# A change to a kernel

A Trainium2 kernel in raw Bass. Each change is traced through the code before it is run; then its result is given, and at the end why.

## The inputs

From the reference program:

~~~python
kernel_name = 'mk_macaron_d1_jaxref_r8_000ea0'
~~~

The reference program's inputs, by name, type and shape:

~~~text
L0_attn_x: float32 [4, 1024, 256]
L0_attn_Wq: float32 [256, 256]
L0_attn_bq: float32 [256]
L0_attn_Wk: float32 [256, 256]
L0_attn_bk: float32 [256]
L0_attn_Wv: float32 [256, 256]
L0_attn_bv: float32 [256]
L0_attn_Wo: float32 [256, 256]
L0_attn_bo: float32 [256]
L0_ffn_W1: float32 [1024, 256]
L0_ffn_W2: float32 [256, 1024]
L0_ffn_W3: float32 [1024, 256]
~~~

## The kernel

This version passes the check below. Parts that the changes do not touch are left out, as marked.

~~~python
from contextlib import ExitStack
import numpy as np
import concourse.bass as bass
from concourse import mybir
F32 = mybir.dt.float32
F32R = mybir.dt.float32r
I32 = mybir.dt.int32
ALU = mybir.AluOpType
ACT = mybir.ActivationFunctionType
AX = mybir.AxisListType
P = 128
B, S, D = 4, 1024, 256
HID = 1024
NH = 16
DH = D // NH
TOK = B * S
CH = 512
NC = TOK // CH
TPC = CH // P
KD = D // P
NHT = HID // P
EPS = 1e-5
QUADS = B * NH // 4
NB = S // P
NEG = -1e38
SCALE = float(DH) ** -0.5
def later(value):
    return not isinstance(value, int) or value > 0
def build_program(nc, x, w1t, w3t, w2t, wqkvo, bqk, bvo, cos_t, sin_t, hadamard, identity, causal, out):
    with ExitStack() as ctx:
        def sb(name, shape, dt=F32, scope=ctx):
            return scope.enter_context(nc.sbuf_tensor(name, shape, dt))
        def sem(name):
            return ctx.enter_context(nc.semaphore(name))
        dve_passed, pool_passed = sem("dve_passed"), sem("pool_passed")
        qk_d = nc.dram_tensor("qk_scratch", [2, 2, NC, D, CH], F32, kind="Internal").ap()
        v_d = nc.dram_tensor("v_scratch", [TOK, NH * 32], F32, kind="Internal").ap()
        x1_d = nc.dram_tensor("x1_scratch", [TOK, D], F32, kind="Internal").ap()
        att_d = nc.dram_tensor("att_scratch", [NC, D, CH], F32, kind="Internal").ap()
        rec_d = nc.dram_tensor("rec_scratch", [QUADS, 4, S], F32, kind="Internal").ap()
        head_d = nc.dram_tensor("head_scratch", [2, 2, S], F32, kind="Internal").ap()
# ... lines 42 to 54 left out
        ps = ctx.enter_context(nc.psum_tensor("ps", [P, 8, CH], F32))
        GATE, LIN, YB, TB = (0, 1), (2, 3), 4, 6
# ... lines 57 to 65 left out
        def ln_buffers(b, t):
            b.stats, b.mv = sb(f"stats{t}", [P, TPC, 6]), sb(f"mv{t}", [P, TPC, 2])
            b.rstd, b.veps, b.newt = sb(f"rstd{t}", [P, TPC]), sb(f"veps{t}", [P, TPC]), sb(f"newt{t}", [P, TPC])
            b.bits = sb(f"bits{t}", [P, TPC], I32)
# ... lines 70 to 117 left out
        def pe_transpose(pe, src, done, bank=TB):
# ... lines 119 to 122 left out
        def pe_up(pe, f, n, hts, banks_free=None):
            for ht in hts:
                g, r = n * NHT + ht, ht % 2
                if ht == 0:
                    pe.wait_ge(xh_ready, KD * n + KD)
                    pe.wait_ge(xl_ready, KD * n + KD)
                    if banks_free is not None and later(banks_free[1]):
                        pe.wait_ge(*banks_free)
                for w_h, w_l, bank, freed, done in ((w1_h, w1_l, GATE[r], silu_ready, gate_ready),
# ... lines 132 to 140 left out
        def pe_down(pe, f, n, tiles):
            for j in tiles:
                dst = ps[:, YB + j // 2, (j % 2) * D:(j % 2 + 1) * D]
                if j % 2 == 0 and later(2 * n - 1 + j // 2):
                    pe.wait_ge(xo_ready, 2 * n - 1 + j // 2)
                for ht in range(NHT):
# ... lines 147 to 154 left out
        def act_x_high(act, dst, n, transposed, done, bank=TB):
            for k in range(KD):
                act.wait_ge(transposed, KD * n + k + 1)
                act.activation(dst[:, k, :], ps[:, bank + k, :], ACT.Identity).then_inc(done, 1)
# ... lines 159 to 164 left out
        def act_hidden_high(act, f, n, ht):
            g, r = n * NHT + ht, ht % 2
            act.wait_ge(hid_ready, g + 1)
            if ht == 0 and later(TPC * n):
                act.wait_ge(y_ready, TPC * n)
            act.activation(f.hh[:, ht, :], f.hid[:, r, :], ACT.Identity).then_inc(hh_ready, 1)
# ... lines 171 to 177 left out
        def dve_x_low(dve, dst, high, n, high_done, done, bank=TB):
# ... lines 179 to 199 left out
        def dve_keep_residual(dve, f, n):
            if later(2 * n):
                dve.wait_ge(xo_ready, 2 * n)
            dve.tensor_copy(f.xres[:], f.xin[:]).then_inc(xres_ready, 1)
# ... lines 204 to 209 left out
        def rows(dram, c):
            return dram[bass.ts(c, CH), :].rearrange("(j p) d -> p j d", p=P)
# ... lines 212 to 228 left out
        NPJ = 2 * KD
        PIECE_BANK = (GATE[0], LIN[0], GATE[1], LIN[1])
# ... lines 231 to 247 left out
            qb = sb("qb", [P, 2, CH], F32, scope)
            swap = sb("swap", [P, 2, CH], F32, scope)
            qcos = sb("qcos", [P, 2, CH], F32, scope)
            rope = sb("rope", [P, 2, CH], F32, scope)
            rope_h, rope_l = sb("rope_h", [P, NPJ, CH], F32R, scope), sb("rope_l", [P, NPJ, CH], F32R, scope)
        q_loaded = [sem(f"q_loaded{a}") for a in range(3)]
        k_loaded = [sem(f"k_loaded{a}") for a in range(3)]
        vq_loaded = [sem(f"vq_loaded{a}") for a in range(3)]
        causal_loaded = sem("causal_loaded")
        clear_ready, ones_made, head_rows_stored = sem("clear_ready"), sem("ones_made"), sem("head_rows_stored")
        score_ready, max_ready, row_max_ready = sem("score_ready"), sem("max_ready"), sem("row_max_ready")
        negmax_loaded = [sem(f"negmax_loaded{r}") for r in range(2)]
        keyed_ready, prob_ready, masked_ready = sem("keyed_ready"), sem("prob_ready"), sem("masked_ready")
        pv_ready, att_ready, att_stored = sem("pv_ready"), sem("att_ready"), sem("att_stored")
        sums_loaded, rec_ready, rec_stored = sem("sums_loaded"), sem("rec_ready"), sem("rec_stored")
        KEYED, SCORE, ATT = 0, 3, 6
        STEPS = 4 * NB
        PIECES = []
        for i in range(NB):
            w = P * (i + 1)
            if w <= CH:
                PIECES.append((i, 0, w, max(w, 256), True))
            else:
                first = 384 if w == 640 else CH
                PIECES.append((i, 0, first, first, False))
                PIECES.append((i, first, w - first, max(w - first, 256), True))
        NP = len(PIECES)
        PER_HEAD = NP + 1
        ORDER = []
        for h in range(4):
            for k in range(NP):
                ORDER.append(("piece", h, k))
                if h and k == 2:
                    ORDER.append(("turn", h - 1, 0))
        ORDER.append(("turn", 3, 0))
        NO = len(ORDER)
        SHARE = (8, 8, 7, 7, 7, 6, 6, 3)
        STEP_PIECES = [(2 if S - (k // 4) * P > CH else 1) for k in range(STEPS)]
        PIECE_AT = [sum(STEP_PIECES[:k]) for k in range(STEPS + 1)]
        NK = PIECE_AT[STEPS]
        TURN_AT = [ORDER.index(("turn", h, 0)) for h in range(4)]
        qst, kst, vq = [None] * 3, [None] * 3, [None] * 3
        with ExitStack() as scope:
            def queries(a):
                qst[a] = [sb(f"qst{a}{g}", [P, S], F32R, scope) for g in range(2)]
            def keys(a):
                kst[a] = [sb(f"kst{a}{h}", [P, S], F32R, scope) for h in range(4)]
            def value_rows(a):
                vq[a] = sb(f"vq{a}", [P, NB, 4, 32], F32, scope)
            queries(1), keys(1), value_rows(1), value_rows(2)
            queries(0), keys(0), value_rows(0)
            queries(2), keys(2)
            prob = sb("prob", [P, 8, S], F32, scope)
        rec_loaded, att_loaded, bias_ready, norm_ready = sem("rec_loaded"), sem("att_loaded"), sem("bias_ready"), sem("norm_ready")
        ah_ready, al_ready, wo_ready, x2_ready = sem("ah_ready"), sem("al_ready"), sem("wo_ready"), sem("x2_ready")
        with ExitStack() as scope:
            input_buffers(f3, scope, 3)
            attn = sb("attn", [P, KD, CH], F32, scope)
            inv = sb("inv", [P, KD, CH], F32, scope)
            ah, al = sb("ah", [P, KD, CH], F32R, scope), sb("al", [P, KD, CH], F32R, scope)
            ffn_buffers(f3, scope, 3)
            def load_residual(sp, c):
                if later(c):
                    sp.wait_ge(xres_ready, NC + c)
                    sp.wait_ge(xn_ready, NC + c)
                sp.dma_start(f3.xin[:], rows(x1_d, c)).then_inc(xin_loaded, 16)
            def load_attention(sp, c):
                b, half = c // 2, c % 2
                if later(c):
                    sp.wait_ge(al_ready, KD * c)
                for k in range(KD):
                    sp.dma_start(attn[:, k, :], att_d[c, k * P:(k + 1) * P, :]).then_inc(att_loaded, 16)
                    sp.dma_start(inv[:, k, :],
                                 rec_d[bass.ds(4 * b + 2 * k, 2), :, bass.ts(half, CH)].rearrange("q h t -> (q h) t")
                                 .unsqueeze(1).broadcast_to([8, DH, CH])).then_inc(rec_loaded, 16)
            def project_attention(pe, c, bank=TB):
                pe.wait_ge(ah_ready, KD * c + KD)
                pe.wait_ge(al_ready, KD * c + KD)
                for j in range(TPC):
                    dst, cols = ps[:, bank + j // 2, (j % 2) * D:(j % 2 + 1) * D], slice(j * P, (j + 1) * P)
                    for k in range(KD):
                        pe.matmul(dst, ah[:, k, cols], wp_h[:, 3, k, :], start=(k == 0), stop=False)
                        pe.matmul(dst, ah[:, k, cols], wp_l[:, 3, k, :], start=False, stop=False)
                        ins = pe.matmul(dst, al[:, k, cols], wp_h[:, 3, k, :], start=False, stop=(k == KD - 1))
                    ins.then_inc(wo_ready, 1)
            def transpose_x2(pe, c, bank=TB):
                pe.wait_ge(xn_ready, NC + c + 1)
                pe_transpose(pe, f3.xn, xT_ready, bank)
            def act_split(act, c):
                for k in range(KD):
                    act.wait_ge(norm_ready, KD * c + k + 1)
                    if k == 0 and later(TPC * c):
                        act.wait_ge(wo_ready, TPC * c)
                    act.activation(ah[:, k, :], attn[:, k, :], ACT.Identity).then_inc(ah_ready, 1)
            def normalise(dve, c):
                dve.wait_ge(att_loaded, 16 * KD * (c + 1))
                dve.wait_ge(rec_loaded, 16 * KD * (c + 1))
                for k in range(KD):
                    dve.tensor_tensor(attn[:, k, :], attn[:, k, :], inv[:, k, :], ALU.mult).then_inc(norm_ready, 1)
            def attention_out(dve, c, bank=TB):
                for j in range(TPC):
                    dve.wait_ge(wo_ready, TPC * c + (j // 2) * 2 + 2)
                    dve.wait_ge(bias_ready, TPC * c + j + 1)
                    dve.tensor_tensor(f3.xin[:, j, :], ps[:, bank + j // 2, (j % 2) * D:(j % 2 + 1) * D],
                                      f3.xin[:, j, :], ALU.add).then_inc(x2_ready, 1)
                dve.wait_ge(x2_ready, TPC * c + TPC)
                ln_stats(dve, f3.xin, f3, NC + c, stats_ready, var_ready, seed_ready)
            def scale_x2(dve, c):
                dve.wait_ge(xT_ready, KD * (NC + c))
                ln_scale(dve, f3.xn, f3.xin, f3, NC + c, rstd_ready, xn_ready)
# ... lines 358 to 362 left out
            def add_bias(pool, c):
                pool.wait_ge(xin_loaded, 16 * (NC + c + 1))
                for j in range(TPC):
                    pool.tensor_tensor(f3.xin[:, j, :], f3.xin[:, j, :], bvo_s[:, 1, :], ALU.add).then_inc(bias_ready, 1)
            def store_rec(sp, q):
                sp.wait_ge(rec_ready, q + 1)
                sp.dma_start(rec_d[q, :, :].rearrange("h (p n) -> (h p) n", n=32), rec[:])\
                  .then_inc(rec_stored, 16)
            def reciprocal(dve, q):
                dve.wait_ge(sums_loaded, 16 * 8 * (q + 1))
                if later(q):
                    dve.wait_ge(rec_stored, 16 * q)
                dve.reciprocal(rec[:], sums[:]).then_inc(rec_ready, 1)
            def clear_keys(pool, a, heads=range(4)):
                for h in heads:
                    if 4 * a + h:
                        pool.wait_ge(clear_ready, 4 * a + h)
                    pool.memset(kst[a][h][:].bitcast(F32), 0.0).then_inc(clear_ready, 1)
            def load_head_rows(sp, a):
                if a == 0:
                    sp.wait_ge(head_rows_stored, 16 * 4)
                sp.wait_ge(clear_ready, 4 * (a + 1))
                for h in range(4):
                    sp.dma_start(kst[a][h][96:98, :].bitcast(F32), head_d[h % 2]).then_inc(k_loaded[a], 16)
            def load_quad(sp, q, a):
                b, u = q // 4, q % 4
                if later(q - 2):
                    sp.wait_ge(pv_ready, NB * (q - 2))
                for part, row in ((0, 0), (1, 32), (0, 64)):
                    for g in range(2):
                        sp.dma_start(qst[a][g][row:row + 32, :].bitcast(F32).rearrange("r (u t) -> r u t", u=2),
                                     qk_d[part, 0, bass.ds(2 * b, 2), bass.ds(64 * u + 32 * g, 32), :]
                                     .rearrange("u r t -> r u t")).then_inc(q_loaded[a], 16)
                for part, row in ((0, 0), (0, 32), (1, 64)):
                    for h in range(4):
                        r = row + DH * (h % 2)
                        sp.dma_start(kst[a][h][r:r + DH, :].bitcast(F32).rearrange("r (u t) -> r u t", u=2),
                                     qk_d[part, 1, bass.ds(2 * b, 2), bass.ds(64 * u + DH * h, DH), :]
                                     .rearrange("u r t -> r u t")).then_inc(k_loaded[a], 16)
                sp.dma_start(vq[a][:].rearrange("p n h d -> p n (h d)"),
                             v_d[bass.ts(b, S), bass.ts(u, P)].rearrange("(n p) f -> p n f", p=P))\
                  .then_inc(vq_loaded[a], 16)
            def load_negmax(sp, q, a):
                for h in range(4):
                    sp.wait_ge(max_ready, NO * q + TURN_AT[h] + 1)
                    sp.dma_start(qst[a][h // 2][96 + h % 2:97 + h % 2, :].bitcast(F32),
                                 negmax[:, h % 2, :].bitcast(F32)).then_inc(negmax_loaded[h % 2], 16)
            def pe_first_pass(pe, q, a, j, n):
                kind, h, k = ORDER[n]
                s, bank = NO * q + n, SCORE + (NO * a + n) % 3
                if n == 0:
                    pe.wait_ge(q_loaded[a], 16 * 6 * (j + 1))
                    pe.wait_ge(k_loaded[a], 16 * (12 * (j + 1) + 4))
                if later(s - 2):
                    pe.wait_ge(max_ready, s - 2)
                if kind == "piece":
                    i, t0, _, cols, _ = PIECES[k]
                    pe.matmul(ps[:, bank, 0:cols], qst[a][h // 2][0:96, i * P:(i + 1) * P],
                              kst[a][h][0:96, t0:t0 + cols], start=True, stop=True).then_inc(score_ready, 1)
                else:
                    pe.wait_ge(row_max_ready, 4 * q + h + 1)
                    pe.transpose(ps[0:NB, bank, 0:P], part_max[:, h % 2, 0:NB], ident[:]).then_inc(score_ready, 1)
            def dve_first_pass(dve, q, a, n):
                kind, h, k = ORDER[n]
                ring = (NO * a + n) % 3
                s, bank, m = NO * q + n, SCORE + ring, part_max[:, h % 2, :]
                dve.wait_ge(score_ready, s + 1)
                if kind == "turn":
                    if later(2 * q + h // 2):
                        dve.wait_ge(negmax_loaded[h % 2], 16 * (2 * q + h // 2))
                    dve.tensor_scalar(negmax[:, h % 2, :], ps[0:NB, bank, 0:P], -1.0, None, ALU.mult)\
                       .then_inc(max_ready, 1)
                    return
                i, _, keys, _, diagonal = PIECES[k]
                to = m[:, i:i + 1] if i < 4 or not diagonal else m[:, 4 + i:5 + i]
                if diagonal:
                    dve.sem_inc(dve_passed)
                    dve.tensor_tensor_reduce(junk[:, ring, 0:keys], ps[:, bank, 0:keys], causal_s[:, CH - keys:CH],
                                             1.0, -3e38, ALU.add, ALU.max, to).then_inc(max_ready, 1)
                else:
                    dve.tensor_reduce(to, ps[:, bank, 0:keys], AX.X, ALU.max).then_inc(max_ready, 1)
                if k == NP - 1:
                    dve.wait_ge(max_ready, s + 1)
                    dve.tensor_tensor(m[:, 4:8], m[:, 4:8], m[:, 8:12], ALU.max).then_inc(row_max_ready, 1)
            with nc.Block() as block:
                @block.sync
                def _(sp):
# ... lines 450 to 459 left out
                    def store_projections(c):
                        for j in range(NPJ):
                            m = NPJ * c + j
                            which, e = j // KD, j % KD
                            sp.wait_ge(rope_h_ready, m + 1)
                            sp.dma_start(qk_d[0, which, c, e * P:(e + 1) * P, :], rope_h[:, j, :].bitcast(F32))\
                              .then_inc(rope_h_stored[j], 16)
                            sp.wait_ge(rope_l_ready, m + 1)
                            sp.dma_start(qk_d[1, which, c, e * P:(e + 1) * P, :], rope_l[:, j, :].bitcast(F32))\
                              .then_inc(rope_l_stored[j], 16)
                        sp.wait_ge(v_kept, TPC * c + TPC)
                        sp.dma_start(rows(v_d, c), vaug[:].rearrange("p j h d -> p j (h d)")).then_inc(v_stored, 16)
                    def store_x1(c):
                        sp.wait_ge(xo_ready, 2 * c + 2)
                        sp.dma_start(rows(x1_d, c), f1.xo[:]).then_inc(xo_stored, 16)
                    load_x(0)
                    sp.dma_start(w1_raw[:], w1t.rearrange("(k p) h -> p k h", p=P)).then_inc(w1_loaded, 16)
                    sp.dma_start(w3_raw[:], w3t.rearrange("(k p) h -> p k h", p=P)).then_inc(w3_loaded, 16)
                    sp.dma_start(ident[:], identity).then_inc(ident_loaded, 16)
                    sp.dma_start(fa[:], w2t.rearrange("(c p) d -> p c d", p=P)).then_inc(w2_loaded, 16)
                    sp.dma_start(had_raw[:], hadamard).then_inc(had_loaded, 16)
                    sp.dma_start(wp_raw[:], wqkvo.rearrange("w (k p) e -> p w k e", p=P)).then_inc(wp_loaded, 16)
                    sp.dma_start(bqk_s[:], bqk).then_inc(bias_loaded, 16)
                    sp.dma_start(bvo_s[:], bvo).then_inc(bias_loaded, 16)
                    sp.dma_start(causal_s[:], causal).then_inc(causal_loaded, 16)
                    sp.wait_ge(ones_made, 2)
                    ones, zeros = (junk[r:r + 1, 0:2, :].rearrange("r b n -> r (b n)") for r in range(2))
                    for h in range(2):
                        for r in range(2):
                            sp.dma_start(head_d[h, r:r + 1], ones if r == h else zeros).then_inc(head_rows_stored, 16)
                    load_x(1)
                    store_x1(0)
                    def steady(c):
                        load_x(c + 1)
                        load_tables(c - 1)
                        store_projections(c - 1)
                        store_x1(c)
                    steady(1)
                    with sp.Fori(2, NC - 1) as c:
                        steady(c)
                    load_tables(NC - 2)
                    store_projections(NC - 2)
                    store_x1(NC - 1)
                    load_tables(NC - 1)
                    for j in range(NPJ):
                        sp.wait_ge(rope_h_stored[j], 16 * (NC - 1))
                        sp.wait_ge(rope_l_stored[j], 16 * (NC - 1))
                    sp.wait_ge(v_stored, 16 * (NC - 1))
                    for a in range(2):
                        load_head_rows(sp, a)
                        load_quad(sp, a, a)
                    store_projections(NC - 1)
                    load_negmax(sp, 0, 0)
                    for j in range(NPJ):
                        sp.wait_ge(rope_h_stored[j], 16 * NC)
                        sp.wait_ge(rope_l_stored[j], 16 * NC)
                    sp.wait_ge(v_stored, 16 * NC)
                    sp.wait_ge(xo_stored, 16 * NC)
                @block.tensor
                def _(pe):
                    def transpose_x(c):
                        pe.wait_ge(xn_ready, c + 1)
                        if later(TPC * (c - 1)):
                            pe.wait_ge(v_kept, TPC * (c - 1))
                        pe_transpose(pe, f1.xn, xT_ready)
                    def transpose_x1(c):
                        pe.wait_ge(x1n_ready, c + 1)
                        pe_transpose(pe, x1n, x1T_ready)
                    def project(c, silu_before, hid_before):
                        pe.wait_ge(x1h_ready, KD * c + KD)
                        pe.wait_ge(x1l_ready, KD * c + KD)
                        for j in range(NPJ):
                            which, e = j // KD, j % KD
                            bank, cols = PIECE_BANK[j], slice(e * P, (e + 1) * P)
                            if j % 2 == 0:
                                pe.wait_ge(silu_ready, silu_before - 1 + j // 2)
                            else:
                                pe.wait_ge(hid_ready, hid_before - 1 + j // 2)
                            for k in range(KD):
                                pe.matmul(ps[:, bank, :], wp_h[:, which, k, cols], x1h[:, k, :], start=(k == 0), stop=False)
                                pe.matmul(ps[:, bank, :], wp_h[:, which, k, cols], x1l[:, k, :], start=False, stop=False)
                                ins = pe.matmul(ps[:, bank, :], wp_l[:, which, k, cols], x1h[:, k, :],
                                                start=False, stop=(k == KD - 1))
                            ins.then_inc(proj_ready, 1)
                        for j in range(TPC):
                            dst, cols = ps[:, TB + j // 2, (j % 2) * D:(j % 2 + 1) * D], slice(j * P, (j + 1) * P)
                            for k in range(KD):
                                pe.matmul(dst, x1h[:, k, cols], wp_h[:, 2, k, :], start=(k == 0), stop=False)
                                pe.matmul(dst, x1h[:, k, cols], wp_l[:, 2, k, :], start=False, stop=False)
                                ins = pe.matmul(dst, x1l[:, k, cols], wp_h[:, 2, k, :], start=False, stop=(k == KD - 1))
                            ins.then_inc(v_ready, 1)
# ... lines 551 to 556 left out
                            pe.matmul(dst, had[:], w2x_l[:, c, :], start=False, stop=True).then_inc(w2_ps_ready, 1)
                    pe.wait_ge(ident_loaded, 16)
                    transpose_x(0)
                    pe.wait_ge(w13_h_ready, 2)
                    pe.wait_ge(w13_l_ready, 2)
                    pe_up(pe, f1, 0, range(5))
                    transform_w2()
                    pe_up(pe, f1, 0, range(5, NHT))
                    pe.wait_ge(w2_h_ready, 1)
                    pe.wait_ge(w2_l_ready, 1)
                    pe_down(pe, f1, 0, (0, 1))
                    transpose_x(1)
                    pe_down(pe, f1, 0, (2, 3))
                    def steady(c):
                        pe_up(pe, f1, c, range(6), banks_free=(qb_ready, NPJ * (c - 1)))
                        transpose_x1(c - 1)
                        pe_up(pe, f1, c, (6, 7))
                        project(c - 1, NHT * c + NHT, NHT * c + NHT)
                    def down(c):
                        pe_down(pe, f1, c, (0, 1, 2))
                        transpose_x(c + 1)
                        pe_down(pe, f1, c, (3,))
                    pe.wait_ge(wp_h_ready, 1)
                    pe.wait_ge(wp_l_ready, 1)
                    steady(1)
                    down(1)
                    with pe.Fori(2, NC - 1) as c:
                        steady(c)
                        down(c)
                    steady(NC - 1)
                    pe_down(pe, f1, NC - 1, range(TPC))
                    pe.wait_ge(v_kept, TPC * (NC - 1))
                    transpose_x1(NC - 1)
                    pe.wait_ge(qb_ready, NPJ * (NC - 1))
                    project(NC - 1, NHT * NC, NHT * NC)
                    pe.wait_ge(qb_ready, NPJ * NC)
                    for n in range(NO):
                        pe_first_pass(pe, 0, 0, 0, n)
                @block.scalar
                def _(act):
                    def biased(c, j):
                        m, r = NPJ * c + j, j % 2
                        act.wait_ge(proj_ready, m + 1)
                        if later(m - 1):
                            act.wait_ge(swap_ready, m - 1)
                            act.wait_ge(cos_ready, m - 1)
                        act.activation(qb[:, r, :], ps[:, PIECE_BANK[j], :], ACT.Identity,
                                       bias=bqk_s[:, j // KD, j % KD:j % KD + 1]).then_inc(qb_ready, 1)
                    def rope_high(c, j):
                        m, r = NPJ * c + j, j % 2
                        act.wait_ge(rope_ready, m + 1)
                        if later(16 * c):
                            act.wait_ge(rope_h_stored[j], 16 * c)
                        act.activation(rope_h[:, j, :], rope[:, r, :], ACT.Identity).then_inc(rope_h_ready, 1)
                    def projections(c):
                        biased(c, 0)
                        for j in range(1, NPJ):
                            biased(c, j)
                            rope_high(c, j - 1)
                        rope_high(c, NPJ - 1)
                    for high, raw, loaded in ((w1_h, w1_raw, w1_loaded), (w3_h, w3_raw, w3_loaded)):
                        act.wait_ge(loaded, 16)
                        act.activation(high[:], raw[:], ACT.Identity).then_inc(w13_h_ready, 1)
                    act_x_high(act, f1.xh, 0, xT_ready, xh_ready)
                    act.wait_ge(had_loaded, 16)
                    act.activation(had[:], had_raw[:], ACT.Identity).then_inc(had_ready, 1)
                    act_up(act, f1, 0, range(4))
                    act.wait_ge(fwht_step, 6)
                    act.activation(w2x_h[:], fb[:], ACT.Identity).then_inc(w2x_h_ready, 1)
                    act_up(act, f1, 0, range(4, 7))
                    act.wait_ge(w2_ps_ready, NHT)
                    act.activation(w2_h[:], ps[:, YB:YB + 4, :].rearrange("p b (c d) -> p (b c) d", d=D), ACT.Identity,
                                   scale=0.5 / 32.0).then_inc(w2_h_ready, 1)
                    act_up(act, f1, 0, (7,))
                    act.wait_ge(wp_loaded, 16)
                    act.activation(wp_h[:], wp_raw[:], ACT.Identity).then_inc(wp_h_ready, 1)
                    act_x_high(act, f1.xh, 1, xT_ready, xh_ready)
                    act.wait_ge(bias_loaded, 32)
                    def steady(c):
                        act_up(act, f1, c, range(6))
                        act_x_high(act, x1h, c - 1, x1T_ready, x1h_ready)
                        act_up(act, f1, c, (6, 7))
                        projections(c - 1)
                    steady(1)
                    act_x_high(act, f1.xh, 2, xT_ready, xh_ready)
                    with act.Fori(2, NC - 1) as c:
                        steady(c)
                        act_x_high(act, f1.xh, c + 1, xT_ready, xh_ready)
                    steady(NC - 1)
                    act_x_high(act, x1h, NC - 1, x1T_ready, x1h_ready)
                    projections(NC - 1)
                @block.vector
                def _(dve):
                    def norm_in(c):
                        dve.wait_ge(xin_loaded, 16 * c + 16)
                        ln_stats(dve, f1.xin, f1, c, stats_ready, var_ready, seed_ready)
                    def scale_in(c):
                        if later(KD * c):
                            dve.wait_ge(xT_ready, KD * c)
                        ln_scale(dve, f1.xn, f1.xin, f1, c, rstd_ready, xn_ready)
                    def norm_mid(c):
                        dve.wait_ge(xo_ready, 2 * c + 2)
                        ln_stats(dve, f1.xo, mid, c, mid_stats, mid_var, mid_seed)
                    def scale_mid(c):
                        if later(KD * c):
                            dve.wait_ge(x1T_ready, KD * c)
                        ln_scale(dve, x1n, f1.xo, mid, c, mid_rstd, x1n_ready)
# ... lines 664 to 681 left out
                    def projections(c):
                        swap_rows(c, 0)
                        for j in range(1, NPJ):
                            swap_rows(c, j)
                            rotate(c, j - 1)
                        rotate(c, NPJ - 1)
                        for j in range(TPC):
                            dve.wait_ge(v_ready, TPC * c + (j // 2) * 2 + 2)
                            if j == 0 and later(16 * c):
                                dve.wait_ge(v_stored, 16 * c)
                            dve.tensor_tensor(vaug[:, j, :, 0:DH],
                                              ps[:, TB + j // 2, (j % 2) * D:(j % 2 + 1) * D].rearrange("p (h d) -> p h d", d=DH),
                                              bvo_s[:, 0, :].rearrange("p (h d) -> p h d", d=DH), ALU.add).then_inc(v_kept, 1)
                    def weights_low(n, low, high, raw):
                        dve.wait_ge(w13_h_ready, n + 1)
                        dve.tensor_tensor(low[:], raw[:], high[:].bitcast(F32), ALU.subtract).then_inc(w13_l_ready, 1)
# ... lines 698 to 731 left out
                    dve_hidden(dve, f1, 0, (7,))
                    dve.memset(vaug[:], 1.0).then_inc(ones_ready, 1)
                    dve.wait_ge(ones_ready, 1)
                    dve.wait_ge(bias_loaded, 32)
                    dve_x_low(dve, f1.xl, f1.xh, 1, xh_ready, xl_ready)
                    dve_residual(dve, f1, 0, 0)
                    dve_keep_residual(dve, f1, 1)
                    norm_mid(0)
                    def steady(c, last):
                        dve_hidden(dve, f1, c, range(2))
                        scale_mid(c - 1)
                        dve_hidden(dve, f1, c, (2,))
                        if not last:
                            norm_in(c + 1)
                        dve_hidden(dve, f1, c, (3,))
                        if not last:
                            scale_in(c + 1)
                        dve_hidden(dve, f1, c, (4, 5))
                        dve_x_low(dve, x1l, x1h, c - 1, x1h_ready, x1l_ready)
                        dve_hidden(dve, f1, c, (6, 7))
                        projections(c - 1)
                        if not last:
                            dve_x_low(dve, f1.xl, f1.xh, c + 1, xh_ready, xl_ready)
                        dve_residual(dve, f1, c, 16 * c)
                        if not last:
                            dve_keep_residual(dve, f1, c + 1)
                        norm_mid(c)
                    steady(1, False)
                    with dve.Fori(2, NC - 1) as c:
                        steady(c, False)
                    steady(NC - 1, True)
                    scale_mid(NC - 1)
                    dve_x_low(dve, x1l, x1h, NC - 1, x1h_ready, x1l_ready)
                    projections(NC - 1)
                    dve.wait_ge(causal_loaded, 16)
                    dve.wait_ge(head_rows_stored, 16 * 4)
                    for n in range(NO):
                        dve_first_pass(dve, 0, 0, n)
                @block.gpsimd
                def _(pool):
                    def times_cos(c, j):
                        m, r = NPJ * c + j, j % 2
                        if j == 0:
                            pool.wait_ge(table_loaded, 32 * c + 32)
                        pool.wait_ge(qb_ready, m + 1)
                        if later(m - 1):
                            pool.wait_ge(rope_ready, m - 1)
                        pool.tensor_tensor(qcos[:, r, :], qb[:, r, :], cos_s[:], ALU.mult).then_inc(cos_ready, 1)
                    def rope_low(c, j):
                        m, r = NPJ * c + j, j % 2
                        pool.wait_ge(rope_h_ready, m + 1)
                        if later(16 * c):
                            pool.wait_ge(rope_l_stored[j], 16 * c)
                        pool.tensor_tensor(rope_l[:, j, :], rope[:, r, :], rope_h[:, j, :].bitcast(F32), ALU.subtract)\
                            .then_inc(rope_l_ready, 1)
                    def projections(c):
                        times_cos(c, 0)
                        for j in range(1, NPJ):
                            times_cos(c, j)
                            rope_low(c, j - 1)
                        rope_low(c, NPJ - 1)
                    ln_rstd(pool, f1, 0, seed_ready, newton_step, rstd_ready)
                    pool_hidden_low(pool, f1, 0, range(4))
                    ln_rstd(pool, f1, 1, seed_ready, newton_step, rstd_ready)
                    pool_hidden_low(pool, f1, 0, range(4, NHT))
                    pool.wait_ge(wp_h_ready, 1)
                    pool.tensor_tensor(wp_l[:], wp_raw[:], wp_h[:].bitcast(F32), ALU.subtract).then_inc(wp_l_ready, 1)
                    ln_rstd(pool, mid, 0, mid_seed, mid_newton, mid_rstd)
                    def steady(c, last):
                        pool_hidden_low(pool, f1, c, range(3))
                        if not last:
                            ln_rstd(pool, f1, c + 1, seed_ready, newton_step, rstd_ready)
                        pool_hidden_low(pool, f1, c, range(3, NHT))
                        projections(c - 1)
                        if last:
                            pool.wait_ge(xo_ready, 2 * NC)
                            clear_keys(pool, 0, (0, 1))
                            pool.wait_ge(clear_ready, 2)
                        ln_rstd(pool, mid, c, mid_seed, mid_newton, mid_rstd)
                    steady(1, False)
                    with pool.Fori(2, NC - 1) as c:
                        steady(c, False)
                    steady(NC - 1, True)
                    clear_keys(pool, 0, (2, 3))
                    clear_keys(pool, 1)
                    pool.wait_ge(clear_ready, 4 * 2)
                    projections(NC - 1)
            with nc.Block() as block:
                @block.sync
                def _(sp):
                    def store_att(q, half):
                        b, u = q // 4, q % 4
                        sp.wait_ge(att_ready, 2 * q + half + 1)
                        for h in range(4):
                            sp.dma_start(att_d[2 * b + half, bass.ds(64 * u + DH * h, DH), :],
                                         att[32 * h:32 * h + DH, half, :]).then_inc(att_stored, 16)
                            sp.dma_start(sums[32 * h + 16 * half:32 * h + 16 * half + 16, :],
                                         att[32 * h + DH:32 * h + DH + 1, half, :]).then_inc(sums_loaded, 16)
                    load_head_rows(sp, 2)
                    def slot(q, a, last=0):
                        if last < 1:
                            load_quad(sp, q + 2, (a + 2) % 3)
                        if last < 2:
                            load_negmax(sp, q + 1, (a + 1) % 3)
                        if last == 2:
                            sp.wait_ge(pv_ready, NB * q)
                            load_attention(sp, 0)
                            load_residual(sp, 0)
                        if later(q):
                            store_rec(sp, q - 1)
                        store_att(q, 0)
                        store_att(q, 1)
                    for q in range(3):
                        slot(q, q)
                    with sp.Fori(1, QUADS // 3 - 1) as j:
                        for a in range(3):
                            slot(3 * j + a, a)
                    slot(QUADS - 4, 0)
                    slot(QUADS - 3, 1)
                    slot(QUADS - 2, 2, last=1)
                    slot(QUADS - 1, 0, last=2)
                @block.tensor
                def _(pe):
                    def keyed(q, a, i, h, b):
                        if i == 0 and b == 0:
                            pe.wait_ge(negmax_loaded[h % 2], 16 * (2 * q + h // 2 + 1))
                        w = S - i * P
                        rows_used = 97 + h % 2
                        lhs = kst[a][h][0:rows_used, i * P:(i + 1) * P]
                        n = STEP_PIECES[4 * i + h]
                        at = PIECE_AT[4 * i + h] + b
                        if later(NK * q + at - 2):
                            pe.wait_ge(prob_ready, NK * q + at - 2)
                        cols = w // n
                        s0 = i * P + b * cols
                        if cols < 256:
                            s0, cols = S - 256, 256
                        pe.matmul(ps[:, KEYED + at % 3, 0:cols], lhs, qst[a][h // 2][0:rows_used, s0:s0 + cols],
                                  start=True, stop=True).then_inc(keyed_ready, 1)
                    def values(q, a, j, i, halves):
                        if i == 0 and 0 in halves:
                            pe.wait_ge(vq_loaded[a], 16 * (j + 1))
                        pe.wait_ge(prob_ready, NK * q + PIECE_AT[4 * i + 4])
                        pe.wait_ge(masked_ready, STEPS * q + 4 * i + 4)
                        for half in halves:
                            if half * CH + CH <= i * P:
                                continue
                            if i == 0 and later(2 * q - 1 + half):
                                pe.wait_ge(att_ready, 2 * q - 1 + half)
                            first = max(i * P, half * CH)
                            for h in range(4):
                                ins = pe.matmul(ps[32 * h:32 * h + 32, ATT + half, first - half * CH:CH],
                                                vq[a][:, i, h, :],
                                                prob[:, 4 * (i % 2) + h, first - i * P:half * CH + CH - i * P],
                                                start=(i == 0), stop=(i == 4 * half + 3), tile_position=(0, 32 * h))
                        if 1 in halves:
                            ins.then_inc(pv_ready, 1)
                    def slot(q, a, j, more=True):
                        n = 0
                        for k in range(STEPS):
                            i, h = k // 4, k % 4
                            if not more and k == 4 * 3:
                                pe.wait_ge(max_ready, NO * QUADS)
                                project_attention(pe, 0, SCORE)
                            for b in range(STEP_PIECES[k]):
                                keyed(q, a, i, h, b)
                                m, pieces = h * STEP_PIECES[k] + b, 4 * STEP_PIECES[k]
                                for _ in range(SHARE[i] * (m + 1) // pieces - SHARE[i] * m // pieces if more else 0):
                                    pe_first_pass(pe, q + 1, (a + 1) % 3, j + (a + 1) // 3, n)
                                    n += 1
                            if i and h == 1:
                                values(q, a, j, i - 1, (0,))
                            if i and h == 2:
                                values(q, a, j, i - 1, (1,))
                        values(q, a, j, NB - 1, (0, 1))
                    for q in range(3):
                        slot(q, q, 0)
                    with pe.Fori(1, QUADS // 3) as j:
                        for a in range(3):
                            slot(3 * j + a, a, j)
                    slot(QUADS - 1, 0, QUADS // 3, more=False)
                    transpose_x2(pe, 0, SCORE)
                @block.scalar
                def _(act):
                    def exponential(q, i, h):
                        if h == 0 and later(NB * q + i - 1):
                            act.wait_ge(pv_ready, NB * q + i - 1)
                        w = S - i * P
                        n = STEP_PIECES[4 * i + h]
                        skip = 256 - w if w < 256 else 0
                        cols = w // n
                        for b in range(n):
                            at = PIECE_AT[4 * i + h] + b
                            act.wait_ge(keyed_ready, NK * q + at + 1)
                            act.activation(prob[:, 4 * (i % 2) + h, b * cols:(b + 1) * cols],
                                           ps[:, KEYED + at % 3, skip:skip + cols], ACT.Exp, scale=SCALE)\
                               .then_inc(prob_ready, 1)
                    def evacuate(q, half):
                        act.wait_ge(pv_ready, NB * q + 4 * half + 4)
                        if later(q):
                            act.wait_ge(att_stored, 16 * 8 * q)
                            act.wait_ge(sums_loaded, 16 * 8 * q)
                        act.activation(att[:, half, :], ps[:, ATT + half, :], ACT.Identity).then_inc(att_ready, 1)
                    def slot(q, last=False):
                        for k in range(STEPS):
                            i, h = k // 4, k % 4
                            if last and k == 4 * 2:
                                act_split(act, 0)
                            if i == 5 and h == 0:
                                evacuate(q, 0)
                            exponential(q, i, h)
                        evacuate(q, 1)
                    slot(0)
                    slot(1)
                    with act.Fori(1, QUADS // 2 - 1) as j:
                        slot(2 * j)
                        slot(2 * j + 1)
                    slot(QUADS - 2)
                    slot(QUADS - 1, last=True)
                    act_x_high(act, f3.xh, NC, xT_ready, xh_ready, SCORE)
                @block.vector
                def _(dve):
                    def slot(q, a):
                        for n in range(NO // 2):
                            dve_first_pass(dve, q + 1, (a + 1) % 3, n)
                        if later(q):
                            reciprocal(dve, q - 1)
                        for n in range(NO // 2, NO):
                            dve_first_pass(dve, q + 1, (a + 1) % 3, n)
                    for q in range(3):
                        slot(q, q)
                    with dve.Fori(1, QUADS // 3) as j:
                        for a in range(3):
                            slot(3 * j + a, a)
                    reciprocal(dve, QUADS - 2)
                    normalise(dve, 0)
                    attention_out(dve, 0, SCORE)
                    scale_x2(dve, 0)
                    dve_x_low(dve, f3.xl, f3.xh, NC, xh_ready, xl_ready, SCORE)
                @block.gpsimd
                def _(pool):
                    clear_keys(pool, 2)
                    pool.wait_ge(clear_ready, 4 * 3)
                    def mask(q, i):
                        for h in range(4):
                            pool.wait_ge(prob_ready, NK * q + PIECE_AT[4 * i + h] + 1)
                            pool.sem_inc(pool_passed)
                            block_ = prob[:, 4 * (i % 2) + h, 0:P]
                            pool.affine_select(out=block_, in_=block_, compare_op=ALU.is_ge, fill=0.0, base=0,
                                               pattern=[[1, P]], channel_multiplier=-1).then_inc(masked_ready, 1)
                    with pool.Fori(0, QUADS - 1) as q:
                        for i in range(NB):
                            mask(q, i)
                    for i in range(NB):
                        mask(QUADS - 1, i)
                        if i == 1:
                            pool_split(pool, 0)
                        if i == 2:
                            add_bias(pool, 0)
                        if i == 5:
                            ln_rstd(pool, f3, NC, seed_ready, newton_step, rstd_ready)
            with nc.Block() as block:
                @block.sync
                def _(sp):
                    def store(c):
                        sp.wait_ge(xo_ready, 2 * (NC + c) + 2)
                        sp.dma_start(rows(out, c), f3.xo[:]).then_inc(xo_stored, 16)
                    load_attention(sp, 1)
                    load_residual(sp, 1)
                    store_rec(sp, QUADS - 1)
                    sp.wait_ge(att_stored, 16 * 8 * QUADS)
                    sp.wait_ge(rec_stored, 16 * QUADS)
                    load_attention(sp, 2)
                    store(0)
                    with sp.Fori(1, NC - 2) as c:
                        load_residual(sp, c + 1)
                        load_attention(sp, c + 2)
                        store(c)
                    load_residual(sp, NC - 1)
                    store(NC - 2)
                    store(NC - 1)
                    sp.wait_ge(xo_stored, 16 * 2 * NC)
                @block.tensor
                def _(pe):
                    with pe.Fori(0, NC - 1) as c:
                        pe_up(pe, f3, NC + c, range(4))
                        project_attention(pe, c + 1)
                        pe_up(pe, f3, NC + c, range(4, NHT))
                        pe_down(pe, f3, NC + c, (0, 1))
                        transpose_x2(pe, c + 1)
                        pe_down(pe, f3, NC + c, (2, 3))
                    pe_up(pe, f3, 2 * NC - 1, range(NHT))
                    pe_down(pe, f3, 2 * NC - 1, range(TPC))
                @block.scalar
                def _(act):
                    with act.Fori(0, NC - 1) as c:
                        act_up(act, f3, NC + c, (0, 1))
                        act_split(act, c + 1)
                        act_up(act, f3, NC + c, range(2, NHT))
                        act_x_high(act, f3.xh, NC + c + 1, xT_ready, xh_ready)
                    act_up(act, f3, 2 * NC - 1, range(NHT))
                @block.vector
                def _(dve):
                    dve_keep_residual(dve, f3, NC)
                    reciprocal(dve, QUADS - 1)
                    with dve.Fori(0, NC - 1) as c:
                        n = NC + c
                        dve_hidden(dve, f3, n, (0,))
                        normalise(dve, c + 1)
                        dve_hidden(dve, f3, n, range(1, 4))
                        attention_out(dve, c + 1)
                        dve_hidden(dve, f3, n, (4, 5))
                        scale_x2(dve, c + 1)
                        dve_hidden(dve, f3, n, (6, 7))
                        dve_x_low(dve, f3.xl, f3.xh, n + 1, xh_ready, xl_ready)
                        dve_residual(dve, f3, n, 16 * n)
                        dve_keep_residual(dve, f3, n + 1)
                    dve_hidden(dve, f3, 2 * NC - 1, range(NHT))
                    dve_residual(dve, f3, 2 * NC - 1, 16 * (2 * NC - 1))
                @block.gpsimd
                def _(pool):
                    with pool.Fori(0, NC - 1) as c:
                        pool_hidden_low(pool, f3, NC + c, (0,))
                        pool_split(pool, c + 1)
                        add_bias(pool, c + 1)
                        pool_hidden_low(pool, f3, NC + c, range(1, 4))
                        ln_rstd(pool, f3, NC + c + 1, seed_ready, newton_step, rstd_ready)
                        pool_hidden_low(pool, f3, NC + c, range(4, NHT))
                    pool_hidden_low(pool, f3, 2 * NC - 1, range(NHT))
def rotary_tables():
# ... lines 1062 to 1065 left out
    return np.tile(np.cos(angle), (P // DH, 1)), np.tile(np.sin(angle) * sign, (P // DH, 1))
def hadamard_matrix(n):
    h = np.ones((1, 1), np.float32)
    while h.shape[0] < n:
        h = np.block([[h, h], [h, -h]])
    return h.astype(np.float32)
def kernel(**inputs):
# ... lines 1073 to 1089 left out
    args = [nc.dram_tensor(k, v.shape, mybir.dt.from_np(v.dtype), kind="ExternalInput").ap() for k, v in arrays.items()]
    out = nc.dram_tensor("out", (TOK, D), F32, kind="ExternalOutput").ap()
# ... lines 1092 to 1095 left out
~~~

## The check

Each version is built for the chip and then run in the instruction-level simulator with its race detector on. The run must end, and the outputs must be finite and agree with the reference within bounds. A version can fail by a data race, a semaphore race, a deadlock, NaN or inf, wrong values, a read of memory that it has not written, or a refusal by the build. The simulator fills memory that was never written with NaN and refuses most reads of bytes that still belong to an earlier tile.

## Change 1, to the kernel above

~~~diff
--- before.py
+++ after.py
@@ -281,7 +281,7 @@
                     ORDER.append(("turn", h - 1, 0))
         ORDER.append(("turn", 3, 0))
         NO = len(ORDER)
-        SHARE = (8, 8, 7, 7, 7, 6, 6, 3)
+        SHARE = (8, 8, 7, 7, 7, 6, 4, 4)
         STEP_PIECES = [(2 if S - (k // 4) * P > CH else 1) for k in range(STEPS)]
         PIECE_AT = [sum(STEP_PIECES[:k]) for k in range(STEPS + 1)]
         NK = PIECE_AT[STEPS]
@@ -402,8 +402,8 @@
                 sp.dma_start(vq[a][:].rearrange("p n h d -> p n (h d)"),
                              v_d[bass.ts(b, S), bass.ts(u, P)].rearrange("(n p) f -> p n f", p=P))\
                   .then_inc(vq_loaded[a], 16)
-            def load_negmax(sp, q, a):
-                for h in range(4):
+            def load_negmax(sp, q, a, heads):
+                for h in heads:
                     sp.wait_ge(max_ready, NO * q + TURN_AT[h] + 1)
                     sp.dma_start(qst[a][h // 2][96 + h % 2:97 + h % 2, :].bitcast(F32),
                                  negmax[:, h % 2, :].bitcast(F32)).then_inc(negmax_loaded[h % 2], 16)
@@ -509,7 +509,7 @@
                         load_head_rows(sp, a)
                         load_quad(sp, a, a)
                     store_projections(NC - 1)
-                    load_negmax(sp, 0, 0)
+                    load_negmax(sp, 0, 0, range(3))
                     for j in range(NPJ):
                         sp.wait_ge(rope_h_stored[j], 16 * NC)
                         sp.wait_ge(rope_l_stored[j], 16 * NC)
@@ -590,7 +590,7 @@
                     pe.wait_ge(qb_ready, NPJ * (NC - 1))
                     project(NC - 1, NHT * NC, NHT * NC)
                     pe.wait_ge(qb_ready, NPJ * NC)
-                    for n in range(NO):
+                    for n in range(NO - 1):
                         pe_first_pass(pe, 0, 0, 0, n)
                 @block.scalar
                 def _(act):
@@ -765,7 +765,7 @@
                     projections(NC - 1)
                     dve.wait_ge(causal_loaded, 16)
                     dve.wait_ge(head_rows_stored, 16 * 4)
-                    for n in range(NO):
+                    for n in range(NO - 1):
                         dve_first_pass(dve, 0, 0, n)
                 @block.gpsimd
                 def _(pool):
@@ -829,10 +829,11 @@
                                          att[32 * h + DH:32 * h + DH + 1, half, :]).then_inc(sums_loaded, 16)
                     load_head_rows(sp, 2)
                     def slot(q, a, last=0):
+                        load_negmax(sp, q, a, (3,))
                         if last < 1:
                             load_quad(sp, q + 2, (a + 2) % 3)
                         if last < 2:
-                            load_negmax(sp, q + 1, (a + 1) % 3)
+                            load_negmax(sp, q + 1, (a + 1) % 3, range(3))
                         if last == 2:
                             sp.wait_ge(pv_ready, NB * q)
                             load_attention(sp, 0)
@@ -895,6 +896,8 @@
                                 project_attention(pe, 0, SCORE)
                             for b in range(STEP_PIECES[k]):
                                 keyed(q, a, i, h, b)
+                                if k == 0 and b == STEP_PIECES[0] - 1:
+                                    pe_first_pass(pe, q, a, j, NO - 1)
                                 m, pieces = h * STEP_PIECES[k] + b, 4 * STEP_PIECES[k]
                                 for _ in range(SHARE[i] * (m + 1) // pieces - SHARE[i] * m // pieces if more else 0):
                                     pe_first_pass(pe, q + 1, (a + 1) % 3, j + (a + 1) // 3, n)
@@ -952,17 +955,19 @@
                 @block.vector
                 def _(dve):
                     def slot(q, a):
+                        dve_first_pass(dve, q, a, NO - 1)
                         for n in range(NO // 2):
                             dve_first_pass(dve, q + 1, (a + 1) % 3, n)
                         if later(q):
                             reciprocal(dve, q - 1)
-                        for n in range(NO // 2, NO):
+                        for n in range(NO // 2, NO - 1):
                             dve_first_pass(dve, q + 1, (a + 1) % 3, n)
                     for q in range(3):
                         slot(q, q)
                     with dve.Fori(1, QUADS // 3) as j:
                         for a in range(3):
                             slot(3 * j + a, a)
+                    dve_first_pass(dve, QUADS - 1, 0, NO - 1)
                     reciprocal(dve, QUADS - 2)
                     normalise(dve, 0)
                     attention_out(dve, 0, SCORE)
~~~

### Trace

1. The hunks in order.
 - `SHARE` goes from (8, 8, 7, 7, 7, 6, 6, 3) to (8, 8, 7, 7, 7, 6, 4, 4).
 - `load_negmax` takes a list of heads.
 - Block 1 sync loads `negmax` for quad 0, heads 0 to 2 only.
 - Block 1 tensor and vector run first-pass items 0 to NO-2 for quad 0.
 - Block 2 sync `slot` begins with `load_negmax(sp, q, a, (3,))`, and the q+1 call covers heads 0 to 2.
 - Block 2 tensor `slot` gains `pe_first_pass(pe, q, a, j, NO - 1)` at k == 0, last b. It touches SCORE banks 3 to 5 and `score_ready`.
 - Block 2 vector `slot` starts with item NO-1 of quad q and ends at NO-2 of quad q+1. One extra call for quad 15 is added. It touches `negmax`, `max_ready` and the SCORE banks.

2. Constants. `PIECES`: rows i = 0 to 3 give one piece each and i = 4 to 7 give two, so NP = 12. `ORDER` has 48 pieces and 4 turns, so NO = 52. The turns stand at 15, 28, 41 and 51. Item 51 is `("turn", 3, 0)`. The old SHARE sums to 52 and the new one to 51, which matches items 0 to 50. The telescoping quotient hands out exactly `SHARE[i]` items per row, so each item of q+1 is issued once in slot q.

3. Totals of `max_ready`: block 1 gives 51. Slots 0 to 14 each give 1 + 51 = 52. The extra call for quad 15 gives 1. The sum is 51 + 780 + 1 = 832 = 52 * 16, which is what `pe.wait_ge(max_ready, NO * QUADS)` needs. The counts close.

4. Does sync stall? In slot q, `load_negmax` for head 3 waits for `max_ready` 52q + 52, supplied by the vector turn of quad q, which needs tensor work from k = 0. The tensor queue needs the result only at k = 3, where `keyed` waits for `negmax_loaded[1]` at 16 * (2q + 2). Sync enters slot q after `store_att(q-1, 1)`, which needs `att_ready` 2q, set by an evacuation that depends on slot q-1 only. No cycle appears there.

5. `negmax` buffer and its semaphores. The head-3 turn waits for `negmax_loaded[1]` at 16 * (2q + 1), which is head 1 of quad q, issued in sync slot q-1 (block 1 for q = 0). Turn 28 of q+1 waits for 16 * (2q + 2), which is head 3 of quad q, issued first in sync slot q. Each DMA on one semaphore is issued after a vector turn that waited for the DMA before it, so two are never in flight on one count. The Trainium skill's page on DMA warns about exactly that sharing, and these waits prevent it.

6. Does the late write to `qst[a][1]` row 97 meet a read? `keyed` for head 2 uses `rows_used = 97`, partitions 0 to 96, and the first pass uses 0 to 95. Head 3 reads row 97 only after its wait. Disjoint partitions settle this.

7. `part_max[:, 1, :]` is read by the transpose of item 51. The next vector write to it is item 12 of q+1, later in the vector program than the turn. That ordering holds only if the turn's `score_ready` wait really stands for the transpose, so the tensor issue order is the next thing to run.

8. Tensor slot q, k = 0, with `STEP_PIECES[0]` = 2 (1024 > 512).
 - b = 0: `keyed(q, a, 0, 0, 0)`. The new test `b == STEP_PIECES[0] - 1` asks for b == 1, so it is false.
 - Still b = 0: m = 0 and pieces = 8, so the range is 8 * 1 // 8 - 0 = 1. The call `pe_first_pass(pe, q + 1, ..., 0)` is issued.
 - b = 1: `keyed(..., 1)`, then `pe_first_pass(pe, q, a, j, 51)`, then m = 1 issues item 1 of q+1.
 The tensor order is therefore item 0 of q+1, then item 51 of q, then item 1 of q+1. The vector order is item 51 of q, then item 0 of q+1. The two orders disagree.

9. Numbers for q = 0, where block 1 leaves `score_ready` = 51 and `max_ready` = 51. Item 0 of quad 1 has s = 52; its wait `max_ready` >= 50 is already met, and its operands for quad 1 were loaded from block 1. It writes bank SCORE + (52 * 1 + 0) % 3 = 4 and raises `score_ready` to 52. The vector engine stands at `dve.wait_ge(score_ready, s + 1)` with s = 51, that is 52. The piece's increment meets it. The vector engine then reads `ps[0:NB, 3, 0:P]`, because (0 + 51) % 3 = 0 gives bank 3.

10. Does anything hold the transpose that writes bank 3 apart from that read? Its waits are `max_ready` >= s - 2 = 49 and `row_max_ready` >= 4, both met since block 1. `keyed` b = 1 before it has at = 1, and `later(NK * 0 + 1 - 2)` is false, so it has no wait. The transpose neither waits for the vector read nor is waited for by it. For q = 0 bank 3 still holds item 48's scores, so the read takes the wrong content if it goes first.

11. The Trainium skill's page on PSUM says that a TensorE write and a VectorE access to one bank and quadrant at once is a collision, and that colliding readers mostly get wrong data. Here partitions 0 to 7 of bank 3 are shared by the transpose's output and the vector read, with no semaphore between them.

12. Could another wait rescue it? The other wait before the vector read is `negmax_loaded[1]`, from the head-1 DMA, which is unrelated to the transpose. Vector item 0 of quad 1 then waits for 53, which the transpose supplies; bank 4 was already written, so that read is sound. The order recurs in every slot with `more` true, q = 0 to 14. Slot 15 issues no q+1 item, so only there does the count match.

13. Is it a semaphore race instead? All `score_ready` increments come from matmul instructions on the tensor queue. The same page says matmuls start and complete in program order, so the 52nd increment is always item 0's. The count is deterministic; what lacks order is the PSUM access. No deadlock follows, because all counts still advance. Wrong negated maxima for head 3 could also follow, but only behind the race. The left-out bodies do not enter this chain.

14. Forecast: the first fault met is in slot 0 of the second block, the vector read of SCORE bank 3 for turn 3 of quad 0 against the tensor transpose into the same bank. It is unordered on every schedule, so the race detector should report a data race before any values are compared.

Verdict before the run: it fails with a data race (chance of passing: 3 in 100).

### Result

The version failed with a data race.

~~~text
PsumBankConflict: PSUM bank conflict (core 0): DVE READ(ps) and the earlier PE WRITE(ps) both use PSUM bank 3, partitions 0-31, and nothing orders them: the earlier instruction is PE instruction #2119 and engine DVE is only synchronized with PE instructions through #2117.
Prior Instruction I-4418 :  PE Matmult wait:S[row_max_ready]>=4 out=[dt.float32@ps_set+1536:[[4096, 8], [1, 128]]] in=[dt.float32@ident_set:[[128, 128], [1, 128]], dt.float32@part_max_set+16:[[32, 128], [1, 8]]] start_tensor_calc=True stop_tensor_calc=True is_transpose=True tile_size=(128, 32) tile_position=(0, 0)  update:S[score_ready]++1
Current Instruction I-8064 : DVE TensorScalarPtr wait:S[negmax_loaded1]>=16 out=[dt.float32r@negmax_set+128:[[256, 8], [1, 128]]] in=[dt.float32@ps_set+1536:[[4096, 8], [1, 128]], -1] op0=AluOpType.mult reverse0=False op1=AluOpType.bypass reverse1=False apply_transpose=False is_tensor_scalar_addr=False is_scalar_tensor_tensor=False is_tensor_tensor_scan=False negate_second_output=False  update:S[max_ready]++1
~~~

## Trying a fix

Steps 8 to 11 found it. I-4418 is the head-3 transpose into bank 3, and I-8064 is the vector read that item 0 of quad 1 releases too early. The tensor queue must issue item 51 before that piece, so the `b` test has to hold at 0.

~~~diff
--- before.py
+++ after.py
@@ -897,5 +897,5 @@
                             for b in range(STEP_PIECES[k]):
                                 keyed(q, a, i, h, b)
-                                if k == 0 and b == STEP_PIECES[0] - 1:
+                                if k == 0 and b == 0:
                                     pe_first_pass(pe, q, a, j, NO - 1)
                                 m, pieces = h * STEP_PIECES[k] + b, 4 * STEP_PIECES[k]
~~~

Tensor and vector both run item 51 of quad q and then item 0 of q + 1, so `score_ready` 52q + 52 belongs to the transpose. The totals stay 832. Item 51 still precedes the head-3 `keyed` at k = 3, and its waits need only earlier items, so no cycle is added. The remaining risk is an ordering fault of the moved `negmax` load that the bank conflict hid; its waits appear to chain through the vector turns. Chance of passing: 91 in 100.

The patched version passed the check.

By the code both engines now take item 51 first, and the check found no fault; the version was not run on a chip. The patch cures the fault and gives up no part of the change: only the transpose moves one `keyed` piece earlier.

## Why change 1 failed

A counting wait names no producer. Item n of quad q waits for `score_ready` 52q + n + 1, which stands for its own matmul only if the tensor engine issues the items in that numbering; that follows from the code. That two engines must not access one bank and quadrant at once is the PSUM page's rule, and the checker asks that the two accesses be ordered. Before the change, the tensor engine finished quad q's 52 items before starting q+1's.

A chip could be harmed: by the PSUM page colliding reads mostly return wrong data, and an early read finds item 48's scores (not run).

The trace in hindsight. The forecast was right. Step 8 decided it by setting the two engines' issue orders side by side; steps 9 and 10 put numbers to it.

Step 7 is false where it says "That ordering holds only if the turn's `score_ready` wait really stands for the transpose". Vector item 12 of quad 1 waits for `score_ready` 65, and item 0 already waits for 53, which the transpose itself supplies, so the overwrite of `part_max` is ordered regardless.

Step 13's possible wrong maxima remain not run. The patched version removes their cause. Its pass agrees with the closures of steps 3 to 6.

To carry over. When an item is moved within the programs of two engines that pair up by one counting semaphore, write out both issue orders for the first trip and check that each wait's count includes the increment of the instruction it relies on. Here that means taking the items in the same order. Equal totals do not show which instruction meets a wait.
